# Two low-rank-adapted linear layers on eight samples, seven-product block multiplication

A Trainium2 kernel in raw Bass, and a series of changes to it. Each change is traced through the code, then its result is given.

Four groups of two samples each run seven block products of eight steps, 224 steps in all, and each step accumulates one output block in bank `acc[s % BANKS]`. The sync queue streams weight blocks, `x` chunks and background chunks and stores the output; the gpsimd queue loads most of the adapters chosen by the ids. The vector engine forms the sums of weight and `x` blocks, the scalar engine writes the float32r high parts, the vector engine subtracts to get the low parts, and the tensor engine multiplies high and low parts in three passes. Between those matmuls it runs background chunks: 32 that push the layer-0 adapters through the weights into `images`, then 64 that project `x` to low rank for the rank update of each output block. Counting semaphores written by hand order all of this, and many of the counts come from a schedule helper such as `made_before` or `released_before`.

## The inputs

The reference program's inputs, by name, type and shape:

~~~text
x: float32 [8, 512, 2048]
itok_B_4_50: int32 [8]
itok_B_0_23: int32 [8]
L0_cond_A: float32 [64, 2048, 16]
L0_cond_B: float32 [64, 16, 2048]
L1_cond_W: float32 [2048, 2048]
L1_cond_b: float32 [2048]
L1_cond_lora_As: float32 [32, 2048, 16]
L1_cond_lora_Bs: float32 [32, 16, 2048]
~~~

## The kernel

This version passes the check below.

~~~python
from contextlib import ExitStack
import concourse.bass as bass
from concourse import mybir
F32 = mybir.dt.float32
F32R = mybir.dt.float32r
I32 = mybir.dt.int32
ALU = mybir.AluOpType
ACT = mybir.ActivationFunctionType
P = 128
NB = 8
T = 512
D = 2048
C = D // P
R = 16
SCALE1 = 32.0 / R
DMA = 16
GROUPS = NB // 2
PRODUCTS = 7
H = C // 2
CH = H // 2
PER_GROUP = PRODUCTS * H
STEPS = GROUPS * PER_GROUP
W_BLOCKS = [((1, 0), (0, 0)), ((0, 0), (1, 1)), ((0, 0), (0, 1)), ((0, 0), None),
            ((0, 1), (1, 1)), ((1, 1), None), ((1, 0), (1, 1))]
W_SIGN = [ALU.subtract, ALU.add, ALU.add, None, ALU.subtract, None, ALU.add]
W_IDENTITY = [-1.0, 2.0, 1.0, 1.0, -1.0, 1.0, 1.0]
COPIED = [0, 1, 4]
RELEASED = [1, 2, 3, 4, 5, 6]
SUMMED = [0, 1, 2, 4, 6]
KEPT_IN = {0: 1, 1: 1, 2: 1, 4: 0, 6: 0}
STAGED = [1, 2, 3, 5, 6]
STREAMED = [2, 3, 5, 6]
RANKED = [3, 4, 5, 6]
W_ONES, W_TWOS, W_PARTS = 3, 2, 2
X_PARTS = 6
BANKS = 4
X_LOAD_AT = (0, 1, 3, 5)
X_SUM_AT = (2, 4, 5, 6)
X_SPLIT_AT = (2, 4, 7, 7)
def split_at(p):
    return X_SPLIT_AT if p > 1 else (4, 5, 7, 7)
IMAGE = 32
def where(s):
    g, rest = divmod(s, PER_GROUP)
    return (g, *divmod(rest, H))
def turn(n):
    return 2 * (n // 2) + 1 - n % 2
def background(s):
    if s >= STEPS:
        return []
    g, i, o = where(s)
    if g:
        places = (0, 2, 4, 5)
        return [IMAGE + 16 * g + 4 * i + places.index(o)] if i < 4 and o in places else []
    if 4 <= s <= 16:
        counts = (2, 2, 2, 3, 2, 3, 2, 3, 2, 3, 3, 2, 3)
        first = sum(counts[:s - 4])
        return list(range(first, first + counts[s - 4]))
    if 19 <= s <= 22:
        return [IMAGE + 2 * (s - 19), IMAGE + 2 * (s - 19) + 1]
    return [IMAGE + 8 + s - 24] if 24 <= s <= 31 else []
def chunk(z):
    return (None, z) if z < IMAGE else (turn((z - IMAGE) // 8), (z - IMAGE) % 8)
def streamed(z):
    n, k = chunk(z)
    return n is None or (k < 4) == (n % 2 == 1)
STEP_OF = {z: s for s in range(STEPS) for z in background(s)}
STREAM = {z: y for y, z in enumerate(z for z in sorted(STEP_OF) if streamed(z))}
CHUNK_OF_STREAM = {y: z for z, y in STREAM.items()}
def raw_slot(y):
    return y % 3 if y < IMAGE else y % 2
def raw_loads(y):
    return sum(raw_slot(u) == raw_slot(y) for u in range(y + 1))
def raw_before(y):
    return max((u for u in range(y) if raw_slot(u) == raw_slot(y)), default=None)
FIRST = {STEP_OF[IMAGE + 8 * turn(n)]: n for n in range(NB)}
LAST = {STEP_OF[IMAGE + 8 * turn(n) + 7]: n for n in range(NB)}
IMAGE_LAST = {STEP_OF[8 * j + 7]: j for j in range(4)}
RANK_SPLIT = {(2, 7): 3, (4, 0): 4, (5, 0): 5, (6, 0): 6}
def has_sum(s):
    g, i, o = where(s)
    return s >= 0 and i in SUMMED and g <= KEPT_IN[i]
def is_made(s):
    return s >= 0 and (has_sum(s) or where(s)[1] not in SUMMED)
def made_before(s):
    return sum(is_made(t) for t in range(s))
def copied_before(s):
    return sum(where(t)[1] in COPIED for t in range(s))
def released_before(s):
    return sum(where(t)[1] in RELEASED for t in range(s))
def keeps_sum(s):
    return has_sum(s) and where(s)[0] == KEPT_IN[where(s)[1]]
def sums_before(s):
    return sum(has_sum(t) for t in range(s))
SUM_STEPS = [s for s in range(STEPS) if has_sum(s)]
def kept_in_slot(s):
    return sum(keeps_sum(t) for t in range(s % W_ONES, s + 1, W_ONES))
def rank_number(g, i):
    return len(RANKED) * g + RANKED.index(i)
def staged_number(p, r):
    g, i = divmod(p, PRODUCTS)
    return CH * (len(STAGED) * g + STAGED.index(i)) + r
def loads_in_slot(p, r):
    g, i = divmod(p, PRODUCTS)
    return 2 * (len(STREAMED) * g + STREAMED.index(i)) + r // 2
def last_staged(p, r):
    q = CH * p + r - 2
    while q // CH % PRODUCTS not in STAGED:
        q -= CH
    return q
def build(nc, x, ids0, ids1, a0_down, b0, w, w_rows, bias, a1, b1, identity, mask, w_sums, images, out):
    with ExitStack() as ctx:
        def sb(name, shape, dt, stack=ctx):
            return stack.enter_context(nc.sbuf_tensor(name, shape, dt))
        def bank(name):
            return ctx.enter_context(nc.psum_tensor(name, [P, T], F32))
        def sem(name):
            return ctx.enter_context(nc.semaphore(name))
        resident = [sb(f"resident{k}", [P, H, T], F32) for k in range(2)]
        x_stage = [sb(f"x_stage{k}", [P, 2, T], F32) for k in range(2)]
        w_one = [sb(f"w_one{k}", [P, H, P], F32) for k in range(W_ONES)]
        w_two = [sb(f"w_two{k}", [P, H, P], F32) for k in range(W_TWOS)]
        w_hi = [sb(f"w_hi{k}", [P, H, P], F32R) for k in range(W_PARTS)]
        w_lo = [sb(f"w_lo{k}", [P, H, P], F32R) for k in range(W_PARTS)]
        bg_raw = [sb(f"bg_raw{k}", [P, 2, T], F32) for k in range(2)]
        bg_hi = [sb(f"bg_hi{k}", [P, 2, T], F32R) for k in range(2)]
        bg_lo = [sb(f"bg_lo{k}", [P, 2, T], F32R) for k in range(2)]
        down_raw = [sb(f"down_raw{k}", [P, C, R], F32) for k in range(2)]
        sums = [sb(f"sums{k}", [P, H, T], F32) for k in range(3)]
        x_hi = [sb(f"x_hi{k}", [P, 2, T], F32R) for k in range(4)]
        x_lo = [sb(f"x_lo{k}", [P, 2, T], F32R) for k in range(4)]
        with ExitStack() as early:
            a1_raw = sb("a1_raw", [P, NB, C, R], F32, early)
            a0_raw = sb("a0_raw", [P, NB, C, R], F32, early)
            a0_hi = sb("a0_hi", [P, C, NB, R], F32R, early)
            a0_lo = sb("a0_lo", [P, C, NB, R], F32R, early)
            b1_rows = sb("b1_rows", [P, T], F32, early)
            across = sb("across", [P, P], F32, early)
            bg_raw.append(sb("bg_raw2", [P, 2, T], F32, early))
        for k in (4, 5):
            x_hi.append(sb(f"x_hi{k}", [P, 2, T], F32R))
            x_lo.append(sb(f"x_lo{k}", [P, 2, T], F32R))
        down = sb("down", [P, C, 4, 2, R], F32R)
        rank_raw = sb("rank_raw", [96, D // 2], F32)
        rank_w = sb("rank_w", [96, D // 2], F32R)
        rank_x = [sb(f"rank_x{k}", [96, T], F32R) for k in range(2)]
        rank_sum = sb("rank_sum", [2 * R, T], F32)
        sb("after_images", [P, P], F32)
        identity_sb = sb("identity_sb", [P, P], F32R)
        bias_sb = sb("bias_sb", [P, C], F32)
        ids_sb = sb("ids_sb", [1, 2, NB], I32)
        image = b1_rows
        mask_sb = sums[1][:, 0, 0:P]
        a1_cols = sums[1][:, CH:H, :].rearrange("p o t -> p (o t)")
        acc = [bank(f"acc{k}") for k in range(BANKS)]
        down_ps = bank("down_ps")
        image_ps = [bank(f"image_ps{k}") for k in range(2)]
        ids_loaded = sem("ids_loaded")
        bias_loaded = sem("bias_loaded")
        a0_loaded = sem("a0_loaded")
        a1_loaded = sem("a1_loaded")
        mask_loaded = sem("mask_loaded")
        b1_rows_loaded = sem("b1_rows_loaded")
        identity_loaded = sem("identity_loaded")
        a1_ready = sem("a1_ready")
        across_done = sem("across_done")
        across_ready = sem("across_ready")
        a0_hi_ready = sem("a0_hi_ready")
        a0_ready = sem("a0_ready")
        image_done = sem("image_done")
        image_ready = sem("image_ready")
        image_stored = sem("image_stored")
        w_one_loaded = [sem(f"w_one_loaded{k}") for k in range(W_ONES)]
        w_two_loaded = [sem(f"w_two_loaded{k}") for k in range(W_TWOS)]
        w_summed = sem("w_summed")
        w_made = sem("w_made")
        w_kept = [sem(f"w_kept{k}") for k in range(W_ONES)]
        w_hi_ready = sem("w_hi_ready")
        w_ready = sem("w_ready")
        resident_loaded = [[sem(f"resident_loaded{k}_{r}") for r in range(CH)] for k in range(2)]
        x_loaded = [sem(f"x_loaded{k}") for k in range(2)]
        x_summed = sem("x_summed")
        x_hi_ready = sem("x_hi_ready")
        x_ready = sem("x_ready")
        x_used = sem("x_used")
        step_done = sem("step_done")
        copied = sem("copied")
        first_added = sem("first_added")
        bank_free = sem("bank_free")
        out_stored = [sem(f"out_stored{o}") for o in range(H)]
        bg_loaded = [sem(f"bg_loaded{k}") for k in range(3)]
        bg_hi_ready = sem("bg_hi_ready")
        bg_ready = sem("bg_ready")
        bg_used = sem("bg_used")
        down_loaded = sem("down_loaded")
        down_hi_ready = sem("down_hi_ready")
        down_ready = sem("down_ready")
        down_copied = sem("down_copied")
        down_added = sem("down_added")
        rank_x_hi_ready = sem("rank_x_hi_ready")
        rank_x_ready = sem("rank_x_ready")
        rank_loaded = sem("rank_loaded")
        rank_hi_ready = sem("rank_hi_ready")
        rank_ready = sem("rank_ready")
        rank_done = sem("rank_done")
        block = ctx.enter_context(nc.Block())
        def f32(ap):
            return ap.bitcast(F32)
        def x_chunk(n, k, r):
            return x[n][:, H * k + 2 * r:H * k + 2 * r + 2, :]
        def x_source(p, r):
            i = p % PRODUCTS
            if i in STAGED:
                return x_stage[r % 2][:, :, :]
            return resident[1 if i == 0 else 0][:, 2 * r:2 * r + 2, :]
        def bg_source(z):
            n, k = chunk(z)
            if streamed(z):
                return bg_raw[raw_slot(STREAM[z])][:, :, :]
            return resident[n % 2][:, 2 * (k % 4):2 * (k % 4) + 2, :]
        def rank_side(i):
            return (0 if i in (5, 6) else 1), (1 if i in (4, 5) else 0)
        @block.sync
        def _(sp):
            def load_w(s):
                g, i, o = where(s)
                one, two = W_BLOCKS[i]
                if s >= W_ONES:
                    sp.wait_ge(w_ready, s - W_ONES + 1)
                    if keeps_sum(s - W_ONES):
                        sp.wait_ge(w_kept[s % W_ONES], DMA * kept_in_slot(s - W_ONES))
                if two and not has_sum(s):
                    made = PER_GROUP * KEPT_IN[i] + s % PER_GROUP
                    sp.wait_ge(w_kept[made % W_ONES], DMA * kept_in_slot(made))
                    source = w_sums[SUMMED.index(i), o]
                else:
                    source = w[H * one[1] + o][:, H * one[0]:H * (one[0] + 1), :]
                sp.dma_start(w_one[s % W_ONES][:, :, :], source).then_inc(w_one_loaded[s % W_ONES], DMA)
                if has_sum(s):
                    k = sums_before(s)
                    if k >= W_TWOS:
                        sp.wait_ge(w_summed, k - W_TWOS + 1)
                    sp.dma_start(w_two[k % W_TWOS][:, :, :], w[H * two[1] + o][:, H * two[0]:H * (two[0] + 1), :])\
                      .then_inc(w_two_loaded[k % W_TWOS], DMA)
            def keep_sum(s):
                if keeps_sum(s):
                    sp.wait_ge(w_made, made_before(s) + 1)
                    sp.dma_start(w_sums[SUMMED.index(where(s)[1]), where(s)[2]], w_one[s % W_ONES][:, :, :])\
                      .then_inc(w_kept[s % W_ONES], DMA)
            def load_resident(g, k, r):
                if g:
                    sp.wait_ge(x_summed, staged_number(PRODUCTS * (g - 1) + 5 + k, r) + 1)
                sp.dma_start(resident[k][:, 2 * r:2 * r + 2, :], x_chunk(2 * g + k, k, r))\
                  .then_inc(resident_loaded[k][r], DMA)
            def load_x(p, r):
                g, i = divmod(p, PRODUCTS)
                if i not in STREAMED:
                    return
                sp.wait_ge(x_ready, last_staged(p, r) + 1)
                source = x_chunk(2 * g + 1, 0, r) if i < 4 else x_chunk(2 * g, 1, r)
                sp.dma_start(x_stage[r % 2][:, :, :], source).then_inc(x_loaded[r % 2], DMA)
            def load_bg(z):
                if not streamed(z):
                    return
                y = STREAM[z]
                if raw_before(y) is not None:
                    sp.wait_ge(bg_ready, CHUNK_OF_STREAM[raw_before(y)] + 1)
                n, k = chunk(z)
                source = w_rows[k // 8][:, 2 * (k % 8):2 * (k % 8) + 2, :] if n is None \
                    else x_chunk(n, 1 - n % 2, k % 4)
                k = raw_slot(y)
                sp.dma_start(bg_raw[k][:, :, :], source).then_inc(bg_loaded[k], DMA)
            def store(s):
                g, i, o = where(s)
                if i not in RANKED:
                    return
                side, half = rank_side(i)
                k = rank_number(g, i)
                sp.wait_ge(bank_free, released_before(s) + 1)
                if k:
                    sp.wait_ge(out_stored[o], DMA * k)
                sp.dma_start(out[C * (2 * g + side) + H * half + o], sums[(2, 1, 2, 0)[i - 3]][:, o, :])\
                  .then_inc(out_stored[o], DMA)
            def adapter(n, table):
                a = sp.value_load(ids_sb[0:1, 1, n:n + 1], min_val=0, max_val=table.shape[0] - 1)
                return table[bass.ds(a, 1)]
            load_w(0)
            for r in range(CH):
                load_resident(0, 1, r)
            load_w(1)
            load_w(2)
            for r in range(2):
                load_resident(0, 0, r)
            for s in range(STEPS):
                g, i, o = where(s)
                p = PRODUCTS * g + i
                keep_sum(s + 1)
                if s + W_ONES < STEPS:
                    load_w(s + W_ONES)
                if s == 0:
                    for r in (2, 3):
                        load_resident(0, 0, r)
                    sp.wait_ge(ids_loaded, 2 * DMA)
                if s in (0, 1):
                    for n in range(4 * s, 4 * s + 4):
                        sp.dma_start(a1_raw[:, n, :, :], adapter(n, a1).rearrange("u p c r -> (u p) c r"))\
                          .then_inc(a1_loaded, DMA)
                if s == 3:
                    sp.dma_start(mask_sb, mask).then_inc(mask_loaded, DMA)
                    sp.dma_start(bias_sb[:, :], bias).then_inc(bias_loaded, DMA)
                if o in X_LOAD_AT and p + 1 < PRODUCTS * GROUPS:
                    load_x(p + 1, X_LOAD_AT.index(o))
                if g + 1 < GROUPS and i == 5 and o < CH:
                    load_resident(g + 1, 0, o)
                if g + 1 < GROUPS and i == 6 and o < 2:
                    load_resident(g + 1, 1, 2 * o)
                    load_resident(g + 1, 1, 2 * o + 1)
                if s >= 2:
                    store(s - 2)
                for z in background(s + 2):
                    if z < IMAGE:
                        load_bg(z)
                for z in background(s + 3):
                    if z >= IMAGE:
                        load_bg(z)
            for s in (STEPS - 2, STEPS - 1):
                store(s)
            for o in range(H):
                sp.wait_ge(out_stored[o], DMA * 4 * GROUPS)
        @block.gpsimd
        def _(pool):
            def adapter(layer, n, table):
                a = pool.value_load(ids_sb[0:1, layer, n:n + 1], min_val=0, max_val=table.shape[0] - 1)
                return table[bass.ds(a, 1)]
            def load_down(n):
                if turn(n):
                    pool.wait_ge(down_ready, turn(n))
                pool.dma_start(down_raw[0][:, :, :], adapter(0, n, b0).rearrange("u p c r -> (u p) c r"))\
                    .then_inc(down_loaded, DMA)
                pool.dma_start(down_raw[1][:, :, :], adapter(1, n, a1).rearrange("u p c r -> (u p) c r"))\
                    .then_inc(down_loaded, DMA)
            def load_rank(g, i):
                side, half = rank_side(i)
                n, cols = 2 * g + side, slice(D // 2 * half, D // 2 * (half + 1))
                if rank_number(g, i):
                    pool.wait_ge(rank_ready, rank_number(g, i))
                pool.wait_ge(image_stored, DMA * 4)
                up = adapter(1, n, b1).rearrange("u r d -> (u r) d")[:, cols]
                for row in range(0, 96, 2 * R):
                    pool.dma_start(rank_raw[row:row + R, :], images[R * n:R * (n + 1), cols])\
                        .then_inc(rank_loaded, DMA)
                    pool.dma_start(rank_raw[row + R:row + 2 * R, :], up).then_inc(rank_loaded, DMA)
            def load_rows(j):
                cols = slice(T * j, T * (j + 1))
                if j:
                    keep_image(j - 1)
                    pool.wait_ge(image_stored, DMA * j)
                for n in range(NB):
                    pool.dma_start(b1_rows[R * n:R * (n + 1), :], adapter(1, n, b1).rearrange("u r d -> (u r) d")[:, cols])\
                        .then_inc(b1_rows_loaded, DMA)
            def keep_image(j):
                pool.wait_ge(image_ready, j + 1)
                pool.dma_start(images[:, T * j:T * (j + 1)], image[:, :]).then_inc(image_stored, DMA)
            pool.dma_start(ids_sb[:, 0, :], ids0).then_inc(ids_loaded, DMA)
            pool.dma_start(ids_sb[:, 1, :], ids1).then_inc(ids_loaded, DMA)
            pool.dma_start(identity_sb[:, :], identity).then_inc(identity_loaded, DMA)
            pool.wait_ge(ids_loaded, 2 * DMA)
            for n in range(NB):
                pool.dma_start(a0_raw[:, n, :, :], adapter(0, n, a0_down).rearrange("u p c r -> (u p) c r"))\
                    .then_inc(a0_loaded, DMA)
            for j in range(4):
                load_rows(j)
            for s in range(STEPS):
                g, i, o = where(s)
                if s + 4 in FIRST:
                    load_down(FIRST[s + 4])
                if s - 2 in IMAGE_LAST and IMAGE_LAST[s - 2] == 3:
                    keep_image(3)
                if i + 1 in RANKED and o == 3:
                    load_rank(g, i + 1)
        @block.tensor
        def _(pe):
            def multiply_chunk(z):
                pe.wait_ge(bg_ready, z + 1)
                n, k = chunk(z)
                hi, lo = bg_hi[z % 2], bg_lo[z % 2]
                if n is None:
                    j, k = divmod(k, 8)
                    ps = image_ps[j % 2]
                    if k == 0 and j >= 2:
                        pe.wait_ge(image_ready, j - 1)
                    if z == 0:
                        pe.wait_ge(a0_ready, 1)
                    for u in range(2):
                        c = 2 * k + u
                        wa = [t[:, c, :, :].rearrange("p n r -> p (n r)") for t in (a0_hi, a0_lo)]
                        pe.matmul(ps[:, :], wa[0], hi[:, u, :], start=(c == 0), stop=False)
                        pe.matmul(ps[:, :], wa[1], hi[:, u, :], start=False, stop=False)
                        if c // BANKS == j:
                            part = ps[:, P * (c % BANKS):P * (c % BANKS + 1)]
                            pe.matmul(part, wa[0], identity_sb[:, :], start=False, stop=False)
                            pe.matmul(part, wa[1], identity_sb[:, :], start=False, stop=False)
                        mm = pe.matmul(ps[:, :], wa[0], lo[:, u, :], start=False, stop=False)
                    mm.then_inc(bg_used, 1)
                    return
                if k == 0:
                    pe.wait_ge(down_ready, turn(n) + 1)
                    if turn(n):
                        pe.wait_ge(down_added, turn(n))
                for u in range(2):
                    c = 2 * k + u
                    weights = down[:, c, :, :, :].rearrange("p h l r -> p (h l r)")
                    pe.matmul(down_ps[:, :], weights, hi[:, u, :], start=(c == 0), stop=False)
                    mm = pe.matmul(down_ps[:, :], weights, lo[:, u, :], start=False, stop=(c == C - 1))
                mm.then_inc(bg_used, 1)
            def end_image(j):
                pe.wait_ge(across_ready, 1)
                pe.wait_ge(b1_rows_loaded, NB * DMA * (j + 1))
                pe.matmul(image_ps[j % 2][:, :], across[:, :], b1_rows[:, :],
                          start=False, stop=True).then_inc(image_done, 1)
            def add_rank(s):
                g, i, o = where(s)
                if i not in RANKED:
                    return
                side, half = rank_side(i)
                if o == 0:
                    pe.wait_ge(rank_ready, rank_number(g, i) + 1)
                    pe.wait_ge(rank_x_ready, turn(2 * g + side) + 1)
                if i == 4:
                    pe.wait_ge(copied, copied_before(s) + 1)
                elif i != 6:
                    pe.wait_ge(first_added, 16 * g + 8 * (i // 5) + o + 1)
                pe.matmul(acc[s % BANKS][:, :], rank_w[:, P * o:P * (o + 1)], rank_x[side][:, :],
                          start=False, stop=True, skip_group_check=True).then_inc(rank_done, 1)
            def step(s):
                g, i, o = where(s)
                p = PRODUCTS * g + i
                ps, ws = acc[s % BANKS], s % W_PARTS
                zs = background(s)
                if s >= BANKS:
                    before = where(s - BANKS)[1]
                    if before in (0, 1):
                        pe.wait_ge(copied, copied_before(s - BANKS) + 1)
                    elif before in RELEASED:
                        pe.wait_ge(bank_free, released_before(s - BANKS) + 1)
                pe.wait_ge(w_ready, s + 1)
                for c in range(H):
                    q = CH * p + c // 2
                    if o == 0 and c % 2 == 0:
                        pe.wait_ge(x_ready, q + 1)
                    hi, lo = x_hi[q % X_PARTS][:, c % 2, :], x_lo[q % X_PARTS][:, c % 2, :]
                    pe.matmul(ps[:, :], w_hi[ws][:, c, :], hi, start=(c == 0), stop=False)
                    pe.matmul(ps[:, :], w_hi[ws][:, c, :], lo, start=False, stop=False)
                    mm = pe.matmul(ps[:, :], w_lo[ws][:, c, :], hi, start=False, stop=(c == H - 1))
                    if o == H - 1 and c in (1, 3):
                        mm.then_inc(x_used, 1)
                    if c == H - 1:
                        mm.then_inc(step_done, 1)
                    if c == 1 and len(zs) > 0:
                        multiply_chunk(zs[0])
                    if c == 3 and s >= 1:
                        add_rank(s - 1)
                    if c == 5 and len(zs) > 1:
                        multiply_chunk(zs[1])
                    if c == 6 and len(zs) > 2:
                        multiply_chunk(zs[2])
                    if c == 6 and s - 1 in IMAGE_LAST:
                        end_image(IMAGE_LAST[s - 1])
            for s in range(5):
                step(s)
            pe.wait_ge(a0_loaded, NB * DMA)
            pe.wait_ge(a1_ready, 1)
            for c in range(C):
                mm = pe.matmul(down_ps[:, 0:P], a1_cols[:, P * c:P * (c + 1)], a0_raw[:, :, c, :], start=(c == 0), stop=(c == C - 1))
            mm.then_inc(across_done, 1)
            for s in range(5, STEPS):
                step(s)
            add_rank(STEPS - 1)
        @block.scalar
        def _(act):
            def split_w(s):
                g, i, o = where(s)
                if is_made(s):
                    act.wait_ge(w_made, made_before(s) + 1)
                else:
                    act.wait_ge(w_one_loaded[s % W_ONES], DMA * (s // W_ONES + 1))
                if s >= W_PARTS:
                    act.wait_ge(step_done, s - W_PARTS + 1)
                act.activation(w_hi[s % W_PARTS][:, :, :], w_one[s % W_ONES][:, :, :], ACT.Copy).then_inc(w_hi_ready, 1)
            def split_x(p, r):
                i, q = p % PRODUCTS, CH * p + r
                if i in STAGED:
                    act.wait_ge(x_summed, staged_number(p, r) + 1)
                else:
                    act.wait_ge(resident_loaded[1 if i == 0 else 0][r], DMA * (p // PRODUCTS + 1))
                if q >= X_PARTS:
                    before, part = divmod(q - X_PARTS, CH)
                    if part < 2:
                        act.wait_ge(x_used, 2 * before + part + 1)
                    else:
                        act.wait_ge(step_done, H * (before + 1))
                if q == 4:
                    act.wait_ge(a1_ready, 1)
                if q == 5:
                    act.wait_ge(across_done, 1)
                    act.wait_ge(a0_ready, 1)
                act.activation(x_hi[q % X_PARTS][:, :, :], x_source(p, r), ACT.Copy).then_inc(x_hi_ready, 1)
            def copy(s):
                g, i, o = where(s)
                if i not in COPIED:
                    return
                if i == 1:
                    act.wait_ge(bank_free, released_before(s) + 1)
                else:
                    act.wait_ge(step_done, s + 1)
                stored = 4 * g + (-1, -2, None, None, 1)[i]
                if stored > 0:
                    act.wait_ge(out_stored[o], DMA * stored)
                act.activation(sums[1 if i == 1 else 2][:, o, :], acc[s % BANKS][:, :], ACT.Copy).then_inc(copied, 1)
            def split_bg(z):
                n, k = chunk(z)
                if streamed(z):
                    y = STREAM[z]
                    act.wait_ge(bg_loaded[raw_slot(y)], DMA * raw_loads(y))
                else:
                    act.wait_ge(resident_loaded[n % 2][k % 4], DMA * (n // 2 + 1))
                if z >= 2:
                    act.wait_ge(bg_used, z - 1)
                act.activation(bg_hi[z % 2][:, :, :], bg_source(z), ACT.Copy).then_inc(bg_hi_ready, 1)
            def split_down(n):
                act.wait_ge(down_loaded, 2 * DMA * (turn(n) + 1))
                if turn(n):
                    act.wait_ge(down_added, turn(n))
                else:
                    act.wait_ge(bg_used, IMAGE)
                act.activation(down[:, :, 0, 0, :], down_raw[0][:, :, :], ACT.Copy)
                act.activation(down[:, :, 0, 1, :], down_raw[1][:, :, :], ACT.Copy, scale=SCALE1).then_inc(down_hi_ready, 1)
            def copy_down(n):
                act.wait_ge(bg_used, IMAGE + 8 * (turn(n) + 1))
                if turn(n) == 0:
                    act.wait_ge(image_stored, 4 * DMA)
                else:
                    act.wait_ge(rank_x_ready, turn(n))
                act.activation(rank_sum[:, :], down_ps[2 * R:4 * R, :], ACT.Copy).then_inc(down_copied, 1)
            def split_rank_x(n):
                act.wait_ge(down_added, turn(n) + 1)
                if n >= 2:
                    act.wait_ge(rank_done, 32 * (n // 2) - (0 if n % 2 == 0 else 16))
                act.activation(rank_x[n % 2][0:2 * R, :], rank_sum[:, :], ACT.Copy)
                act.activation(rank_x[n % 2][2 * R:4 * R, :], rank_sum[:, :], ACT.Copy).then_inc(rank_x_hi_ready, 1)
            def split_rank(g, i):
                m = rank_number(g, i)
                act.wait_ge(rank_loaded, 6 * DMA * (m + 1))
                if m:
                    act.wait_ge(rank_done, H * m)
                act.activation(rank_w[:, :], rank_raw[:, :], ACT.Copy).then_inc(rank_hi_ready, 1)
            split_w(0)
            for r in range(CH):
                split_x(0, r)
            split_w(1)
            for s in range(STEPS):
                g, i, o = where(s)
                p = PRODUCTS * g + i
                if 1 <= s < STEPS - 1:
                    split_w(s + 1)
                if s >= 1:
                    copy(s - 1)
                if s == 1:
                    act.wait_ge(a0_loaded, NB * DMA)
                    act.activation(a0_hi[:, :, :, :], a0_raw[:, :, :, :].rearrange("p n c r -> p c n r"), ACT.Copy)\
                       .then_inc(a0_hi_ready, 1)
                if s == 2:
                    act.wait_ge(a1_loaded, NB * DMA)
                    act.activation(a1_cols.rearrange("p (c n r) -> p c n r", c=C, n=NB),
                                   a1_raw[:, :, :, :].rearrange("p n c r -> p c n r"), ACT.Copy).then_inc(a1_ready, 1)
                if o in split_at(p + 1)[:2] and p + 1 < PRODUCTS * GROUPS:
                    split_x(p + 1, split_at(p + 1).index(o))
                if s - 1 in LAST:
                    copy_down(LAST[s - 1])
                if s:
                    for z in background(s + 1):
                        split_bg(z)
                if s - 1 in LAST:
                    split_rank_x(LAST[s - 1])
                if s + 1 in FIRST:
                    split_down(FIRST[s + 1])
                if (i, o) in RANK_SPLIT:
                    split_rank(g, RANK_SPLIT[i, o])
                if o == X_SPLIT_AT[2] and p + 1 < PRODUCTS * GROUPS:
                    split_x(p + 1, 2)
                    split_x(p + 1, 3)
        @block.vector
        def _(dve):
            def make_w(s):
                if s >= STEPS or not is_made(s):
                    return
                g, i, o = where(s)
                one = w_one[s % W_ONES]
                dve.wait_ge(w_one_loaded[s % W_ONES], DMA * (s // W_ONES + 1))
                if has_sum(s):
                    k = sums_before(s)
                    dve.wait_ge(w_two_loaded[k % W_TWOS], DMA * (k // W_TWOS + 1))
                    dve.tensor_tensor(one[:, :, :], one[:, :, :], w_two[k % W_TWOS][:, :, :], W_SIGN[i])\
                       .then_inc(w_summed, 1)
                    dve.wait_ge(w_summed, k + 1)
                if s == 0:
                    dve.wait_ge(identity_loaded, DMA)
                dve.scalar_tensor_tensor(out=one[:, o, :], in0=f32(identity_sb[:, :]), scalar=W_IDENTITY[i],
                                         in1=one[:, o, :], op0=ALU.mult, op1=ALU.add).then_inc(w_made, 1)
            def split_w(s):
                dve.wait_ge(w_hi_ready, s + 1)
                dve.tensor_tensor(w_lo[s % W_PARTS][:, :, :], w_one[s % W_ONES][:, :, :],
                                  f32(w_hi[s % W_PARTS][:, :, :]), ALU.subtract).then_inc(w_ready, 1)
            def sum_x(p, r):
                g, i = divmod(p, PRODUCTS)
                if i not in STAGED:
                    return
                stage, cs = x_stage[r % 2][:, :, :], slice(2 * r, 2 * r + 2)
                if i == 1:
                    for k in range(2):
                        dve.wait_ge(resident_loaded[k][r], DMA * (g + 1))
                    if last_staged(p, r) >= 0:
                        dve.wait_ge(x_ready, last_staged(p, r) + 1)
                    dve.tensor_tensor(stage, resident[0][:, cs, :], resident[1][:, cs, :], ALU.add).then_inc(x_summed, 1)
                    return
                dve.wait_ge(x_loaded[r % 2], DMA * (loads_in_slot(p, r) + 1))
                dve.tensor_tensor(stage, stage, resident[1 if i in (3, 6) else 0][:, cs, :],
                                  ALU.subtract if i in (2, 6) else ALU.add).then_inc(x_summed, 1)
            def split_x(p, r):
                q = CH * p + r
                dve.wait_ge(x_hi_ready, q + 1)
                dve.tensor_tensor(x_lo[q % X_PARTS][:, :, :], x_source(p, r),
                                  f32(x_hi[q % X_PARTS][:, :, :]), ALU.subtract).then_inc(x_ready, 1)
            def split_bg(z):
                dve.wait_ge(bg_hi_ready, z + 1)
                dve.tensor_tensor(bg_lo[z % 2][:, :, :], bg_source(z), f32(bg_hi[z % 2][:, :, :]), ALU.subtract)\
                   .then_inc(bg_ready, 1)
            def add(s):
                g, i, o = where(s)
                ps = acc[s % BANKS][:, :]
                a0, b1, mid = (t[:, o, :] for t in sums)
                if i in (1, 2, 3, 5):
                    dve.wait_ge(step_done, s + 1)
                if i == 1:
                    dve.wait_ge(copied, copied_before(s - H) + 1)
                    if g:
                        dve.wait_ge(out_stored[o], DMA * 4 * g)
                    dve.tensor_tensor(a0, mid, ps, ALU.add).then_inc(bank_free, 1)
                if i == 2:
                    dve.wait_ge(copied, copied_before(s - H) + 1)
                    dve.tensor_tensor(b1, b1, ps, ALU.add).then_inc(bank_free, 1)
                if i == 3:
                    dve.tensor_tensor(b1, b1, ps, ALU.subtract).then_inc(first_added, 1)
                if i == 5:
                    dve.wait_ge(copied, copied_before(s - H) + 1)
                    dve.tensor_tensor(a0, a0, ps, ALU.subtract).then_inc(first_added, 1)
            def complete(s):
                g, i, o = where(s)
                if i not in RANKED:
                    return
                tile, f = sums[(2, 1, 2, 0)[i - 3]][:, o, :], H * rank_side(i)[1] + o
                if rank_number(g, i) == 0 and o == 0:
                    dve.wait_ge(bias_loaded, DMA)
                dve.wait_ge(rank_done, H * rank_number(g, i) + o + 1)
                dve.scalar_tensor_tensor(out=tile, in0=acc[s % BANKS][:, :], scalar=bias_sb[:, f:f + 1], in1=tile,
                                         op0=ALU.add, op1=ALU.add).then_inc(bank_free, 1)
            def split_down(n):
                dve.wait_ge(down_hi_ready, turn(n) + 1)
                dve.tensor_tensor(down[:, :, 1, 0, :], down_raw[0][:, :, :], f32(down[:, :, 0, 0, :]), ALU.subtract)
                dve.scalar_tensor_tensor(out=down[:, :, 1, 1, :], in0=down_raw[1][:, :, :], scalar=SCALE1,
                                         in1=f32(down[:, :, 0, 1, :]), op0=ALU.mult, op1=ALU.subtract)\
                   .then_inc(down_ready, 1)
            def add_down(n):
                dve.wait_ge(down_copied, turn(n) + 1)
                dve.tensor_tensor(rank_sum[:, :], down_ps[0:2 * R, :], rank_sum[:, :], ALU.add).then_inc(down_added, 1)
            def split_rank_x(n):
                dve.wait_ge(rank_x_hi_ready, turn(n) + 1)
                dve.tensor_tensor(rank_x[n % 2][4 * R:6 * R, :], rank_sum[:, :], f32(rank_x[n % 2][0:2 * R, :]),
                                  ALU.subtract).then_inc(rank_x_ready, 1)
            def split_rank(g, i):
                dve.wait_ge(rank_hi_ready, rank_number(g, i) + 1)
                lo = rank_w[2 * R:4 * R, :]
                dve.tensor_tensor(lo, rank_raw[2 * R:4 * R, :], f32(lo), ALU.subtract).then_inc(rank_ready, 1)
            make_w(0)
            split_w(0)
            for r in range(CH):
                split_x(0, r)
            make_w(1)
            split_w(1)
            make_w(2)
            for s in range(STEPS):
                g, i, o = where(s)
                p = PRODUCTS * g + i
                if s >= 1:
                    add(s - 1)
                if 1 <= s < STEPS - 1:
                    split_w(s + 1)
                if p + 1 < PRODUCTS * GROUPS:
                    if o in X_SUM_AT:
                        sum_x(p + 1, X_SUM_AT.index(o))
                    if o in split_at(p + 1)[:2]:
                        split_x(p + 1, split_at(p + 1).index(o))
                if s - 1 in LAST:
                    add_down(LAST[s - 1])
                if s:
                    make_w(s + 2)
                    for z in background(s + 1):
                        split_bg(z)
                if s == 1:
                    dve.wait_ge(a0_hi_ready, 1)
                    dve.tensor_tensor(a0_lo[:, :, :, :], a0_raw[:, :, :, :].rearrange("p n c r -> p c n r"),
                                      f32(a0_hi[:, :, :, :]), ALU.subtract).then_inc(a0_ready, 1)
                if s >= 1:
                    complete(s - 1)
                if s == 5:
                    dve.wait_ge(across_done, 1)
                    dve.wait_ge(mask_loaded, DMA)
                    dve.tensor_tensor(across[:, :], down_ps[:, 0:P], mask_sb, ALU.mult).then_inc(across_ready, 1)
                if s - 2 in IMAGE_LAST:
                    j = IMAGE_LAST[s - 2]
                    dve.wait_ge(image_done, j + 1)
                    dve.tensor_copy(image[:, :], image_ps[j % 2][:, :]).then_inc(image_ready, 1)
                if s - 1 in IMAGE_LAST and IMAGE_LAST[s - 1] == 3:
                    dve.wait_ge(bg_used, IMAGE)
                    dve.memset(f32(down[:, :, 2:4, :, :]), 0.0)
                if s - 1 in LAST:
                    split_rank_x(LAST[s - 1])
                if s + 1 in FIRST:
                    split_down(FIRST[s + 1])
                if (i, o) in RANK_SPLIT:
                    split_rank(g, RANK_SPLIT[i, o])
                if o == X_SPLIT_AT[2] and p + 1 < PRODUCTS * GROUPS:
                    split_x(p + 1, 2)
                    split_x(p + 1, 3)
            add(STEPS - 1)
            complete(STEPS - 1)
def kernel(x, itok_B_4_50, itok_B_0_23, L0_cond_A, L0_cond_B, L1_cond_W, L1_cond_b,
           L1_cond_lora_As, L1_cond_lora_Bs):
    import numpy as np
    import concourse.bacc as bacc
    from concourse.bass_utils import run_bass_kernel_spmd
    def laid(a, shape, order):
        return np.ascontiguousarray(np.asarray(a).reshape(shape).transpose(order))
    n0, n1 = L0_cond_A.shape[0], L1_cond_lora_As.shape[0]
    arrays = {
        "x": laid(x, (NB, T, C, P), (0, 3, 2, 1)),
        "ids0": laid(itok_B_4_50, (1, NB), (0, 1)),
        "ids1": laid(itok_B_0_23, (1, NB), (0, 1)),
        "a0_down": laid(L0_cond_A, (n0, C, P, R), (0, 2, 1, 3)),
        "b0": laid(L0_cond_B, (n0, R, C, P), (0, 3, 2, 1)),
        "w": laid(L1_cond_W, (C, P, C, P), (0, 3, 2, 1)),
        "w_rows": laid(L1_cond_W, (D // T, T, C, P), (0, 3, 2, 1)),
        "bias": laid(L1_cond_b, (C, P), (1, 0)),
        "a1": laid(L1_cond_lora_As, (n1, C, P, R), (0, 2, 1, 3)),
        "b1": laid(L1_cond_lora_Bs, (n1, R, D), (0, 1, 2)),
        "identity": np.eye(P, dtype=np.float32),
        "mask": np.kron(np.eye(NB), np.full((R, R), SCALE1)).astype(np.float32),
    }
    nc = bacc.Bacc("TRN2", target_bir_lowering=False, num_devices=1, dynamic_dma_scratch_size=1024)
    aps = [nc.dram_tensor(name, a.shape, mybir.dt.from_np(a.dtype), kind="ExternalInput").ap()
           for name, a in arrays.items()]
    w_sums = nc.dram_tensor("w_sums", (len(SUMMED), H, P, H, P), F32, kind="Internal").ap()
    images = nc.dram_tensor("images", (P, D), F32, kind="Internal").ap()
    out = nc.dram_tensor("out", (NB * C, P, T), F32, kind="ExternalOutput").ap()
    build(nc, *aps, w_sums, images, out)
    got = run_bass_kernel_spmd(nc, [arrays], core_ids=[0]).results[0]["out"]
    return np.ascontiguousarray(got.reshape(NB, C, P, T).transpose(0, 3, 1, 2)).reshape(NB, T, D)
~~~

## The check

Each version is built for the chip and then run in the instruction-level simulator with its race detector on. The run must end, and the outputs must be finite and agree with the reference within bounds. A version can fail by a data race (a PSUM bank conflict among them), a semaphore race, a deadlock, NaN or inf, wrong values, a read of memory that it has not written, or a refusal by the build. The simulator fills memory that was never written with NaN and refuses most reads of bytes that still belong to an earlier tile.

## Change 1, to the kernel above

~~~diff
--- before.py
+++ after.py
@@ -441,7 +441,7 @@
                     before = where(s - BANKS)[1]
                     if before in (0, 1):
                         pe.wait_ge(copied, copied_before(s - BANKS) + 1)
-                    elif before in RELEASED:
+                    if before in RELEASED:
                         pe.wait_ge(bank_free, released_before(s - BANKS) + 1)
                 pe.wait_ge(w_ready, s + 1)
                 for c in range(H):
@@ -509,10 +509,7 @@
                 g, i, o = where(s)
                 if i not in COPIED:
                     return
-                if i == 1:
-                    act.wait_ge(bank_free, released_before(s) + 1)
-                else:
-                    act.wait_ge(step_done, s + 1)
+                act.wait_ge(step_done, s + 1)
                 stored = 4 * g + (-1, -2, None, None, 1)[i]
                 if stored > 0:
                     act.wait_ge(out_stored[o], DMA * stored)
~~~

The change lets the scalar engine's `copy` of product 1 wait on `step_done` instead of `bank_free`, and makes the tensor engine wait on both `copied` and `bank_free` before reusing such a bank. Two things are to be checked: whether `step` overwrites an `acc` bank only after both its readers finish, and whether `copy` and `add` never access the same `acc` bank at the same time.

Each product 1 bank has two readers: `copy` on the scalar engine, which raises `copied`, and `add` on the vector engine, which raises `bank_free`. Step 12 reuses the bank of step 8 and now waits for `copied` 9 (`copied_before(8)` is 8) and `bank_free` 1 (`released_before(8)` is 0). Those counts are the two reads of step 8, so the tensor engine overwrites nothing early.

Both readers of step 8 use `acc[0]` on all 128 partitions. `copy(8)` now waits for `step_done` 9 alone, since `stored` is -2. `add(8)` waits for `step_done` 9 and for `copied` `copied_before(0) + 1` = 1, which `copy(0)` already supplied; `copy(8)` is the ninth increment. One matmul therefore releases both reads, and no count puts either before the other. The Trainium skill's page "PSUM — Partial Sum Buffer" says that two engines on one bank and quadrant collide, reads against reads included, with wrong data returned. The unordered pair on `acc[0]` is a data race, harmful on the chip too.

Verdict: it fails with a data race.

Result: the version failed with a data race.

~~~text
PsumBankConflict: PSUM bank conflict (core 0): DVE READ(acc0) and the earlier Activation READ(acc0) both use PSUM bank 0, partitions 0-31, and nothing orders them: the earlier instruction is Activation instruction #44 and engine DVE is only synchronized with Activation instructions through #42. Two engines may not access one 2048-byte PSUM bank within the same 32-partition quadrant at the same time, reads included and whether or not their bytes overlap (here partitions 0-127 on Activation and 0-127 on DVE): the bank is one single-ported RAM per partition and the hardware does not arbitrate. On trn2 the NEFF runs to completion and NRT reports TRAINIUM_NC_ERROR_TYPE_PSUM_COLLISION (NRT_EXEC_COMPLETED_WITH_ERR, code 1004), a colliding read can return corrupted data and a colliding Activation or DVE write is mostly dropped; measured for every pairing of a PE write, an Activation read or write and a DVE read or write in one block, clean across quadrants and across banks. Order the two with a semaphore wait, or put them on different banks. (neuron-cc's scheduler fences such pairs, in a pass concourse does not run; Tile serializes the accesses to each PSUM bank.)
[cut]
~~~

## Change 2, to the kernel above

~~~diff
--- before.py
+++ after.py
@@ -441,7 +441,7 @@
                     before = where(s - BANKS)[1]
                     if before in (0, 1):
                         pe.wait_ge(copied, copied_before(s - BANKS) + 1)
-                    elif before in RELEASED:
+                    if before in RELEASED:
                         pe.wait_ge(bank_free, released_before(s - BANKS) + 1)
                 pe.wait_ge(w_ready, s + 1)
                 for c in range(H):
~~~

The change makes the tensor engine wait on `bank_free` as well as `copied` before it reuses an `acc` bank that held a step of product 1. Two things are to be checked: whether `released_before(s - BANKS) + 1` equals the `bank_free` count that `add` reaches for that step, and whether `add` reaches it without needing anything from the tensor step that now waits.

`bank_free` rises once for each step of products 1 to 6: in `add` for products 1 and 2, in `complete` for 3 to 6. The vector engine handles step `s - 1` in iteration `s`, so the increments come in step order. `released_before` counts exactly those steps. Step 12 reuses the bank of step 8 and waits for 0 + 1 = 1, the increment of `add(8)`. Step 68 reuses that of step 64; group 0 released 48 steps and steps 56–63 release none, so it waits for 49, the increment of `add(64)`. The counts match.

`add(8)` opens vector iteration 9 and needs `step_done` 9 and `copied` 1. The iteration before it ends its background work with chunk 13, whose `split_bg` needs `bg_used` 12, reached in tensor step 9 at `c == 1`. In group 1, `add(64)` also needs `out_stored[0]` 64, the fourth store of group 0, issued in sync iteration 50. None of this asks for tensor step 12 or 68. Moreover, `copy` of product 1 itself waits for this `bank_free` count before raising `copied`, so the added wait closes no circle.

Verdict: it passes the check.

Result: the version passed the check.

## Change 3, to the kernel above

~~~diff
--- before.py
+++ after.py
@@ -561,15 +561,17 @@
             for s in range(STEPS):
                 g, i, o = where(s)
                 p = PRODUCTS * g + i
+                if s >= 1 and where(s - 1)[1] != 1:
+                    copy(s - 1)
                 if 1 <= s < STEPS - 1:
                     split_w(s + 1)
-                if s >= 1:
+                if s >= 1 and where(s - 1)[1] == 1:
                     copy(s - 1)
-                if s == 1:
+                if s == 2:
                     act.wait_ge(a0_loaded, NB * DMA)
                     act.activation(a0_hi[:, :, :, :], a0_raw[:, :, :, :].rearrange("p n c r -> p c n r"), ACT.Copy)\
                        .then_inc(a0_hi_ready, 1)
-                if s == 2:
+                if s == 3:
                     act.wait_ge(a1_loaded, NB * DMA)
                     act.activation(a1_cols.rearrange("p (c n r) -> p c n r", c=C, n=NB),
                                    a1_raw[:, :, :, :].rearrange("p n c r -> p c n r"), ACT.Copy).then_inc(a1_ready, 1)
@@ -577,13 +579,13 @@
                     split_x(p + 1, split_at(p + 1).index(o))
                 if s - 1 in LAST:
                     copy_down(LAST[s - 1])
+                if s + 1 in FIRST:
+                    split_down(FIRST[s + 1])
                 if s:
                     for z in background(s + 1):
                         split_bg(z)
                 if s - 1 in LAST:
                     split_rank_x(LAST[s - 1])
-                if s + 1 in FIRST:
-                    split_down(FIRST[s + 1])
                 if (i, o) in RANK_SPLIT:
                     split_rank(g, RANK_SPLIT[i, o])
                 if o == X_SPLIT_AT[2] and p + 1 < PRODUCTS * GROUPS:
~~~

The change reorders the scalar engine: most `copy` calls precede `split_w`, the `a0_hi` and `a1_cols` writes come one iteration later, and `split_down` precedes `split_bg`. Two things are to be checked: whether the scalar engine reaches the `a0_hi` write while the vector engine waits on `a0_hi_ready` at `s == 1`, and whether `split_down` gets `down_added` without needing the `split_bg` calls now behind it.

In vector iteration 1, `split_w(2)` and `make_w(3)` stand before `dve.wait_ge(a0_hi_ready, 1)`. The scalar engine now writes `a0_hi` in iteration 2, after `copy(1)`, which needs `step_done` 2, and `split_w(3)`, which needs `w_made` 4 and `step_done` 2. `make_w(3)` has raised the fourth `w_made`, and tensor step 1 needs only `w_ready` 2 from the vector prologue. The write is reached and the vector engine goes on. `a1_cols`, written in iteration 3, precedes its uses: the tensor engine asks for `a1_ready` after step 4, and `split_x` with `q == 4` comes in iteration 4.

The tightest `split_down` is in iteration 23, for turn 1, and waits for `down_added` 1. `copy_down` stands ahead of it and needs `bg_used` 40; chunk 39 is multiplied in step 22 and was split in iteration 21. `add_down` precedes the vector engine's own `split_bg`, so `down_added` reaches 1 without chunk 40, the one now behind. Turn 0, in iteration 18, needs `bg_used` 32, and chunk 31 was split in iteration 15. A moved `copy(s - 1)` needs `step_done` `s`, which `split_w(s + 1)` needs too, and otherwise only a store of an earlier product. No wait of these `copy` or `split_down` calls depends on what moved back.

Verdict: it passes the check.

Result: the version passed the check.
